# Gated cross-attention block followed by a softmax-routed mixture of experts

A Trainium2 kernel in raw Bass, and a series of changes to it. Each change is traced through the code, then its result is given.

The kernel runs one hand-synchronised program per engine inside an `nc.Block()`, and counting semaphores give the order between the programs. Attention is computed over blocks of token tiles with a row maximum, and the expert phase then runs `SPANS` = 2 spans of 512 tokens, each in `FU` units of 128 hidden columns. For each expert `pe` accumulates its output in one of the two banks of `MPAIR`, and the vector engine adds the bias and multiplies by the routing weight in `scale_output`, into `acc` for expert 0 and otherwise into one of two `y_r` slots. Pool adds the slots into `acc`; `pe` transposes the sum into a `UB` bank, and the vector engine applies the gate and the residual to form `result`. In the last span the last two experts bypass Pool: `pe` transposes their `y_r` slots directly, the final one in two parts, and `sync` and the scalar engine store the two parts.

## The inputs

The reference program's inputs, by name, type and shape:

~~~text
x: float32 [1, 1024, 128]
ctx_768: float32 [1, 6404, 96]
g_xattn: float32 [1]
g_ffn: float32 [1]
L0_xattn_Wq: float32 [128, 128]
L0_xattn_bq: float32 [128]
L0_xattn_Wk: float32 [96, 128]
L0_xattn_bk: float32 [128]
L0_xattn_Wv: float32 [96, 128]
L0_xattn_bv: float32 [128]
L0_ffn_W1: float32 [8, 128, 512]
L0_ffn_b1: float32 [8, 512]
L0_ffn_W2: float32 [8, 512, 128]
L0_ffn_b2: float32 [8, 128]
L0_ffn_Wr: float32 [128, 8]
L0_ffn_br: float32 [8]
~~~

## The kernel

This version passes the check below. Parts that the changes do not touch are left out, as marked.

~~~python
from contextlib import ExitStack
import concourse.bass as bass
from concourse import mybir
F32 = mybir.dt.float32
F32R = mybir.dt.float32r
ALU = mybir.AluOpType
ACT = mybir.ActivationFunctionType
AX = mybir.AxisListType
P = 128
BANK = 512
BLOCK_TILES = [2, 3, 3]
NB = len(BLOCK_TILES)
FIRST_TILE = [sum(BLOCK_TILES[:b]) for b in range(NB)]
SPANS = 2
TRANSPOSE_GROUP = 8
LAG = 2
P_RING = 3
H_LAG = 3
H_RING = 4
W_RING = 2
EPS = 1e-5
STEPS = ["u_copy", "project", "gate", "residual", "stats", "normalize", "turn", "split", "logits", "shift",
         "compare", "exp", "rank", "weights", "pick", "share", "turn_r", "copy_r"]
POST_ATTENTION = dict(zip(STEPS, [3, 5, 5, 6, 7, 9, 12, 13, 14, 15, 16, 17, 17, 18, 19, 20, 23, 24]))
POST_EXPERTS = dict(zip(STEPS, [2, 4, 5, 6, 7, 9, 12, 13, 14, 15, 16, 18, 18, 20, 22, 23, 25, 26]))
def attention_experts(nc, x, ctx, g_xattn, g_ffn, wq, bq, wk, bk, wv, bv, w1, b1, w2, b2, wr, br, out):
    _, NTOK, D = x.shape
    _, NKEY, C = ctx.shape
    HID = wq.shape[1]
    E, _, H = w1.shape
    NT = NTOK // P
    FULL = NKEY // P
    TAIL = NKEY - FULL * P
    NC = FULL + 1
    CA = C + 1
    NG = -(-NC // TRANSPOSE_GROUP)
    UNITS = -(-NC // 2)
    HC = H // P
    FU = E * HC
    SPAN_TILES = NT // SPANS
    SPAN = SPAN_TILES * P
    SCALE = float(HID) ** -0.5
    MAXN = max(BLOCK_TILES) * P
    assert D == P and HID == P and sum(BLOCK_TILES) == NT and TAIL > 0 and C == 96 and SPAN <= BANK
    BLOCKS_FOR = [NB - 1 if (s + 1) * SPAN_TILES <= FIRST_TILE[-1] else NB for s in range(SPANS)]
# ... lines 46 to 49 left out
    def group_chunks(g):
        return range(g * TRANSPOSE_GROUP, min((g + 1) * TRANSPOSE_GROUP, NC))
    def unit_chunks(i):
        return range(2 * i, min(2 * i + 2, NC))
    NMAX = -(-NKEY // BANK)
    SLOTS = [[(t, w * BANK, min(BANK, NKEY - w * BANK), w) for w in range(NMAX) for t in range(n)]
             for n in BLOCK_TILES]
    SLOTS_BEFORE = [sum(len(s) for s in SLOTS[:b]) for b in range(NB)]
    MAX_ROW_UNIT = UNITS - 2
    def slots_at(b, i):
        if b + 1 == NB or i >= MAX_ROW_UNIT - 2:
            return []
        n = len(SLOTS[b + 1])
        return range(i * n // (MAX_ROW_UNIT - 2), (i + 1) * n // (MAX_ROW_UNIT - 2))
    def split_unit(e):
        last_chunk = ((e + 1) * H - 1) // C
        return last_chunk // 2
    with ExitStack() as stack:
        def sb(name, shape, dt=F32):
            return stack.enter_context(nc.sbuf_tensor(name, shape, dt))
        def sem(name):
            return stack.enter_context(nc.semaphore(name))
# ... lines 72 to 88 left out
        NROW = E * HC + E
# ... lines 90 to 138 left out
        r_dram = nc.dram_tensor("routing", [E, NTOK], F32).ap()
        ps = stack.enter_context(nc.psum_tensor("ps", [P, 8, BANK], F32))
        SPAIR = [ps[:, 0:2, :], ps[:, 2:4, :]]
        MPAIR = ps[:, 4:6, :]
        UB = [ps[:, 6, :], ps[:, 7, :]]
# ... lines 144 to 152 left out
        x_turned, x_copied = sem("x_turned"), sem("x_copied")
        q_made, q_copied, qk_made, qk_copied, q_lo_ready = sem("q_made"), sem("q_copied"), sem("qk_made"), sem("qk_copied"), sem("q_lo_ready")
        ctx_turned, ctxT_hi_ready, ctxT_f_ready, ctxT_lo_ready = sem("ctx_turned"), sem("ctxT_hi_ready"), sem("ctxT_f_ready"), sem("ctxT_lo_ready")
        ctx_hi_ready, ctx_lo_ready = sem("ctx_hi_ready"), sem("ctx_lo_ready")
        max_scores, max_reduced, nmax_ready, max_row, row_ready = sem("max_scores"), sem("max_reduced"), sem("nmax_ready"), sem("max_row"), sem("row_ready")
        scores_ready, ex_ready, lo_ready, ex_used = sem("scores_ready"), sem("ex_ready"), sem("lo_ready"), sem("ex_used")
        u_copied, projected, resid_ready, logits_ready, soft_in, exp_ready = sem("u_copied"), sem("projected"), sem("resid_ready"), sem("logits_ready"), sem("soft_in"), sem("exp_ready")
        xT_lo_ready, routed_ready, r_turned, r_copied = sem("xT_lo_ready"), sem("routed_ready"), sem("r_turned"), sem("r_copied")
        w_hi_ready, w_lo_ready = sem("w_hi_ready"), sem("w_lo_ready")
        h_made, h_ready, h_lo_ready, h_used = sem("h_made"), sem("h_ready"), sem("h_lo_ready"), sem("h_used")
        r_stored, y_scaled, y_added = sem("r_stored"), sem("y_scaled"), sem("y_added")
        r_b_in = [sem("r_b_in0"), sem("r_b_in1")]
        sum_turned, y_turned, result_ready = sem("sum_turned"), sem("y_turned"), sem("result_ready")
        dve_step = sem("dve_step")
        def width(b):
            return BLOCK_TILES[b] * P
        def tiles(b):
            return slice(FIRST_TILE[b], FIRST_TILE[b] + BLOCK_TILES[b])
        def span(b):
            return slice(FIRST_TILE[b] * P, (FIRST_TILE[b] + BLOCK_TILES[b]) * P)
        Q_STEPS = {(b, step): 3 * (b - 1) + k for b in range(1, NB) for k, step in enumerate(("turn", "q", "qk"))}
        assert max(Q_STEPS.values()) < NG
        def flat(pair):
            return pair.rearrange("p k n -> p (k n)")
        assert POST_ATTENTION["copy_r"] < UNITS
        TURN_UNIT = 8
        assert POST_EXPERTS["copy_r"] < FU
        def half_tiles(k):
            return slice(k * SPAN_TILES, (k + 1) * SPAN_TILES)
        END_PARTS = 2
        END_TILES = SPAN_TILES // END_PARTS
        def last_tiles(part):
            start = (SPANS - 1) * SPAN_TILES + part * END_TILES
            return slice(start, start + END_TILES)
        def half(k):
            return slice(k * SPAN, (k + 1) * SPAN)
        def step_at(b, i, name):
            return (POST_ATTENTION if b < NB - 1 else POST_EXPERTS)[name] == i
        def bank_of_hidden(u):
            return ps[:, u % 4, :]
        def ex_pair(buf, slot, chunks, n):
            return buf[:, slot, 0:len(chunks) * n].rearrange("p (k n) -> p k n", n=n)
        def hid(buf, u):
            return buf[:, :, :].rearrange("p r n -> p (r n)")[:, (u % H_RING) * SPAN:(u % H_RING + 1) * SPAN]
        block = stack.enter_context(nc.Block())
        @block.sync
        def _(sync):
            sync.dma_start(tok[:, :, :], xv).then_inc(x_in, 16)
            sync.dma_start(wk_sb[0:C, :], wk).then_inc(small_in, 16)
            sync.dma_start(wk_sb[C:CA, :], bk.rearrange("(a h) -> a h", a=1)).then_inc(small_in, 16)
            for g in range(NG):
                js = group_chunks(g)
                whole = min(js[-1] + 1, FULL)
                sync.dma_start(raw[:, js[0]:whole, :], ctxv[:, js[0]:whole, :]).then_inc(ctx_in[g], 16)
            sync.wait_ge(pad_zeroed, 1)
            sync.dma_start(raw[0:TAIL, FULL, :], ctx[0, FULL * P:NKEY, :]).then_inc(ctx_in[NG - 1], 16)
            sync.dma_start(wv_sb[0:C, 0:HID], wv).then_inc(w_consts_in, 16)
            sync.dma_start(wv_sb[C:CA, 0:HID], bv.rearrange("(a h) -> a h", a=1)).then_inc(w_consts_in, 16)
            sync.dma_start(wr_sb[:, :], wr).then_inc(w_consts_in, 16)
            sync.dma_start(br_sb[:, :], br.rearrange("(a e) -> a e", a=1).partition_broadcast(P)).then_inc(w_consts_in, 16)
            sync.dma_start(gates[:, 0:1], g_xattn.rearrange("(a e) -> a e", a=1).partition_broadcast(P)).then_inc(w_consts_in, 16)
            sync.dma_start(gates[:, 1:2], g_ffn.rearrange("(a e) -> a e", a=1).partition_broadcast(P)).then_inc(w_consts_in, 16)
            sync.dma_start(rows[0:E * HC, :], b1.rearrange("e (c p) -> (e c) p", p=P)).then_inc(w_consts_in, 16)
            sync.dma_start(rows[E * HC:NROW, :], b2).then_inc(w_consts_in, 16)
            for e in range(E):
                if e >= W_RING:
                    sync.wait_ge(w_lo_ready, e - W_RING + 1)
                slot, landed = w_raw[:, e % W_RING, :, :], w_in[e % W_RING]
                sync.dma_start(slot[:, 0, :], w1[e]).then_inc(landed, 16)
                sync.dma_start(slot[:, 1, :].rearrange("p (c d) -> p c d", d=D),
                               w2[e].rearrange("(c p) d -> p c d", p=P)).then_inc(landed, 16)
            def fetch_routing(k, e):
                sync.wait_ge(r_stored, 16 * BLOCKS_FOR[k])
                if k * E + e >= 2:
                    sync.wait_ge(y_scaled, k * E + e - 1)
                row = r_dram[e:e + 1, half(k)].partition_broadcast(P).rearrange("p a n -> p (a n)")
                sync.dma_start(r_b[:, e % 2, :], row).then_inc(r_b_in[e % 2], 16)
            for k in range(SPANS):
                for e in range(E):
                    fetch_routing(k, e)
                    if k and e == TURN_UNIT // HC:
                        sync.wait_ge(result_ready, k)
                        sync.dma_start(outv[:, half_tiles(k - 1), :], result[:, half_tiles(k - 1), :]).then_inc(out_done, 16)
            sync.wait_ge(result_ready, SPANS)
            sync.dma_start(outv[:, last_tiles(0), :], result[:, last_tiles(0), :]).then_inc(out_done, 16)
            sync.wait_ge(out_done, 16 * (SPANS + 1))
        @block.gpsimd
        def _(pool):
            steps = [0]
            def step(ins):
                steps[0] += 1
                ins.then_inc(pool_step, 1)
                pool.wait_ge(pool_step, steps[0])
            step(nc.gpsimd.memset(ident[:, :], 0.0))
            nc.gpsimd.affine_select(out=ident[:, :], in_=ident[:, :], compare_op=ALU.not_equal, fill=1.0,
                                    base=0, pattern=[[-1, P]], channel_multiplier=1).then_inc(ident_ready, 1)
            nc.gpsimd.memset(raw[:, FULL, :], 0.0).then_inc(pad_zeroed, 1)
            step(nc.gpsimd.memset(minus_half[:, :], -0.5))
            def inverse_deviation(k):
                which, b = k // NB, k % NB
                pool.wait_ge(var_ready, k + 1)
                nc.gpsimd.tensor_tensor(rstd[:, which, tiles(b)], veps[:, which, tiles(b)],
                                        minus_half[:, tiles(b)], ALU.pow).then_inc(rstd_ready, 1)
# ... lines 256 to 285 left out
            nc.gpsimd.affine_select(out=earlier[:, :, :], in_=earlier[:, :, :], compare_op=ALU.is_gt, fill=0.0,
                                    base=0, pattern=[[1, E], [-1, E]], channel_multiplier=0).then_inc(earlier_ready, 1)
            for b in range(NB - 1):
                inverse_deviation(NB + b)
            def add_output(k, e):
                if e:
                    pool.wait_ge(y_scaled, k * E + e + 1)
                    if e > 1:
                        pool.wait_ge(y_added, k * (E - 1) + e - 1)
                    nc.gpsimd.tensor_tensor(acc[:, half(k)], acc[:, half(k)], y_r[:, e % 2, :],
                                            ALU.add).then_inc(y_added, 1)
            for e in range(E):
                pool.wait_ge(w_hi_ready, e + 1)
                nc.gpsimd.tensor_tensor(w1_lo[:, e * H:(e + 1) * H], w_raw[:, e % W_RING, 0, :],
                                        w1_hi[:, e * H:(e + 1) * H].bitcast(F32), ALU.subtract)
                nc.gpsimd.tensor_tensor(w2_lo[:, e, :, :].rearrange("p c d -> p (c d)"),
                                        w_raw[:, e % W_RING, 1, :],
                                        w2_hi[:, e, :, :].rearrange("p c d -> p (c d)").bitcast(F32),
                                        ALU.subtract).then_inc(w_lo_ready, 1)
            for k in range(SPANS):
                for e in range(E if k < SPANS - 1 else E - 2):
                    if k == 0 and e == 1:
                        inverse_deviation(2 * NB - 1)
                    add_output(k, e)
        @block.scalar
        def _(act):
            act.dma_start(wq_sb[:, :], wq).then_inc(small_in, 16)
            act.dma_start(bq_sb[:, :], bq.rearrange("(h a) -> h a", a=1)).then_inc(small_in, 16)
            act.preload_act_table(ACT.Exp)
            act.wait_ge(small_turned, 1)
            nc.scalar.copy(wkT[:, :], UB[1][:, 0:CA]).then_inc(small_copied, 1)
            def copy_ctxT(g):
                js = group_chunks(g)
                w = len(js) * P
                rows_ = CA if g + 1 < NG else C
                act.wait_ge(ctx_turned, g + 1)
                if g == 0:
                    act.wait_ge(psum_ones, 1)
                nc.scalar.copy(ctxT_hi[0:rows_, js[0] * P:js[0] * P + w],
                               flat(SPAIR[g % 2])[0:rows_, 0:w]).then_inc(ctxT_hi_ready, 1)
                if g >= 2:
                    act.wait_ge(ctxT_lo_ready, g - 1)
                half = g % 2 * TRANSPOSE_GROUP * P
                nc.scalar.copy(ctxT_f[0:C, half:half + w], flat(SPAIR[g % 2])[0:C, 0:w]).then_inc(ctxT_f_ready, 1)
            def copy_ctx(g):
                js = group_chunks(g)
                act.wait_ge(ctx_in[g], 16 if js[-1] < FULL else 32)
                nc.scalar.copy(ch[:, js[0]:js[-1] + 1, 0:C], raw[:, js[0]:js[-1] + 1, :]).then_inc(ctx_hi_ready, 1)
            def copy_x(b):
                act.wait_ge(x_turned, b + 1)
                nc.scalar.copy(xT[:, span(b)], UB[0][:, 0:width(b)]).then_inc(x_copied, 1)
            def copy_q(b):
                act.wait_ge(q_made, b + 1)
                nc.scalar.activation(qT[:, 0:width(b)], UB[1][:, 0:width(b)], ACT.Identity,
                                     bias=bq_sb[:, :]).then_inc(q_copied, 1)
            def copy_qk(b):
                act.wait_ge(qk_made, b + 1)
                nc.scalar.activation(q_f[:, span(b)], UB[0][0:CA, 0:width(b)], ACT.Copy, scale=SCALE)
                nc.scalar.activation(q_hi[:, span(b)], UB[0][0:CA, 0:width(b)], ACT.Copy,
                                     scale=SCALE).then_inc(qk_copied, 1)
# ... lines 346 to 363 left out
            def post(b, i):
                n = width(b)
                if step_at(b, i, "u_copy"):
                    act.wait_ge(ex_used, (b + 1) * UNITS)
                    nc.scalar.copy(u_sb[:, 0:n], UB[b % 2][0:CA, 0:n]).then_inc(u_copied, 1)
                if step_at(b, i, "turn"):
                    act.wait_ge(x_turned, NB + b + 1)
                    nc.scalar.copy(xT[:, span(b)], UB[b % 2][:, 0:n])
                    nc.scalar.copy(xT_hi[:, span(b)], UB[b % 2][:, 0:n]).then_inc(x_copied, 1)
                if step_at(b, i, "exp"):
                    act.wait_ge(soft_in, b + 1)
                    nc.scalar.activation(le[:, tiles(b), :], ld[:, tiles(b), :], ACT.Exp).then_inc(exp_ready, 1)
                if step_at(b, i, "copy_r"):
                    act.wait_ge(r_turned, b + 1)
                    nc.scalar.copy(rT[:, span(b)], UB[b % 2][0:E, 0:n]).then_inc(r_copied, 1)
                    act.wait_ge(r_copied, b + 1)
                    act.dma_start(r_dram[:, span(b)], rT[:, span(b)]).then_inc(r_stored, 16)
            for b in range(NB):
                n = width(b)
                for i in range(UNITS):
                    u = b * UNITS + i
                    js = unit_chunks(i)
                    act.wait_ge(scores_ready, u + 1)
                    if u == 0:
                        act.wait_ge(ctxT_lo_ready, NG)
                    if u >= P_RING:
                        act.wait_ge(ex_used, u - P_RING + 1)
                        act.wait_ge(lo_ready, u - P_RING + 1)
                    scores = SPAIR[u % 2][:, 0:len(js), 0:n]
                    nc.scalar.activation(ex_pair(ex, u % P_RING, js, n), scores, ACT.Exp)
# ... lines 394 to 396 left out
            for k in range(SPANS):
                for i in range(FU):
                    u = k * FU + i
                    act.wait_ge(h_made, u + 1)
                    if u >= H_RING:
                        act.wait_ge(h_used, u - H_RING + 1)
                        act.wait_ge(h_lo_ready, u - H_RING + 1)
                    else:
                        act.wait_ge(ex_used, NB * UNITS)
                    src = bank_of_hidden(u)[:, 0:SPAN]
                    nc.scalar.activation(hid(ex, u), src, ACT.Relu, bias=cols[:, i:i + 1])
                    nc.scalar.activation(hid(ex_hi, u), src, ACT.Relu, bias=cols[:, i:i + 1]).then_inc(h_ready, 1)
                    if k == 0:
                        post(NB - 1, u)
            act.wait_ge(result_ready, SPANS - 1 + END_PARTS)
            act.dma_start(outv[:, last_tiles(1), :], result[:, last_tiles(1), :]).then_inc(out_done, 16)
        @block.vector
        def _(dve):
            steps = [0]
            def step(ins):
                steps[0] += 1
                ins.then_inc(dve_step, 1)
                dve.wait_ge(dve_step, steps[0])
            def statistics(which, b):
                for t in range(BLOCK_TILES[b]):
                    last = nc.vector.bn_stats(stats[:, which, FIRST_TILE[b] + t, :], tok[:, FIRST_TILE[b] + t, :])
                step(last)
                for t in range(BLOCK_TILES[b]):
                    last = nc.vector.bn_aggr(mv[:, which, FIRST_TILE[b] + t, :], stats[:, which, FIRST_TILE[b] + t, :])
                step(last)
                nc.vector.tensor_scalar(veps[:, which, tiles(b)], mv[:, which, tiles(b), 1], EPS, None,
                                        ALU.add).then_inc(var_ready, 1)
            def normalize(which, b):
                dve.wait_ge(rstd_ready, which * NB + b + 1)
                for t in range(FIRST_TILE[b], FIRST_TILE[b] + BLOCK_TILES[b]):
                    last = nc.vector.tensor_scalar(norm[:, t, :], tok[:, t, :], mv[:, which, t, 0:1],
                                                   rstd[:, which, t:t + 1], ALU.subtract, ALU.mult)
                last.then_inc(norm_ready, 1)
            def split_q(b):
                dve.wait_ge(qk_copied, b + 1)
                nc.vector.tensor_tensor(q_lo[:, span(b)], q_f[0:C, span(b)], q_hi[0:C, span(b)].bitcast(F32),
                                        ALU.subtract).then_inc(q_lo_ready, 1)
            def reduce_max(b, s):
                t, _, w, place = SLOTS[b][s]
                dve.wait_ge(max_scores, SLOTS_BEFORE[b] + s + 1)
                nc.vector.tensor_reduce(pmax[:, FIRST_TILE[b] + t, place:place + 1], MPAIR[:, s % 2, 0:w], AX.X,
                                        ALU.max).then_inc(max_reduced, 1)
            def finish_max(b):
                dve.wait_ge(max_reduced, SLOTS_BEFORE[b] + len(SLOTS[b]))
                nc.vector.tensor_reduce(nmax[:, tiles(b)], pmax[:, tiles(b), :], AX.X, ALU.max,
                                        negate=True).then_inc(nmax_ready, 1)
            def row_max(b):
                dve.wait_ge(max_row, b + 1)
                nc.vector.tensor_tensor(q_hi[C:CA, span(b)], MPAIR[C:CA, 0, 0:width(b)], q_f[C:CA, span(b)],
                                        ALU.add).then_inc(row_ready, 1)
            nc.vector.memset(flat(SPAIR[0])[C:CA, :], 1.0)
            nc.vector.memset(flat(SPAIR[1])[C:CA, :], 1.0).then_inc(psum_ones, 1)
            dve.wait_ge(x_in, 16)
            statistics(0, 0)
            normalize(0, 0)
# ... lines 457 to 528 left out
            def round_weights(e):
                dve.wait_ge(ex_used, (NB - 1) * UNITS + split_unit(e) + 1)
                dve.wait_ge(w_in[e % W_RING], 32 * (e // W_RING + 1))
                nc.vector.tensor_copy(w1_hi[:, e * H:(e + 1) * H], w_raw[:, e % W_RING, 0, :])
                nc.vector.tensor_copy(w2_hi[:, e, :, :].rearrange("p c d -> p (c d)"),
                                      w_raw[:, e % W_RING, 1, :]).then_inc(w_hi_ready, 1)
            for b in range(NB):
                n = width(b)
                for i in range(UNITS):
                    u = b * UNITS + i
                    js = unit_chunks(i)
                    for s in slots_at(b, i):
                        reduce_max(b + 1, s)
                    dve.wait_ge(ex_ready, u + 1)
                    if u >= P_RING:
                        dve.wait_ge(ex_used, u - P_RING + 1)
                    m = len(js) * n
                    nc.vector.tensor_tensor(ex_lo[:, u % P_RING, 0:m], ex[:, u % P_RING, 0:m],
# ... lines 547 to 554 left out
                    if b:
                        post(b - 1, i)
            def scale_output(k, e, part=0, parts=1):
                w = SPAN // parts
                cut = slice(part * w, (part + 1) * w)
                if part == 0:
                    dve.wait_ge(h_used, k * FU + (e + 1) * HC)
                    dve.wait_ge(r_b_in[e % 2], 16 * (k * E // 2 + e // 2 + 1))
                    if k * (E - 1) + e > 2 and e:
                        dve.wait_ge(y_added, k * (E - 1) + max(e - 2, 0))
                dst = y_r[:, e % 2, cut] if e else acc[:, half(k)]
                nc.vector.scalar_tensor_tensor(out=dst, in0=MPAIR[:, e % 2, cut],
                                               scalar=cols[:, E * HC + e:E * HC + e + 1],
                                               in1=r_b[:, e % 2, cut], op0=ALU.add, op1=ALU.mult).then_inc(y_scaled, 1)
            def finish_span(k):
                dve.wait_ge(y_turned, k + 1)
                src = UB[0][:, 0:SPAN].rearrange("p (t d) -> p t d", d=P)
                nc.vector.scalar_tensor_tensor(out=result[:, half_tiles(k), :], in0=src, scalar=tanh_g[:, 1:2],
                                               in1=tok[:, half_tiles(k), :], op0=ALU.mult, op1=ALU.add).then_inc(result_ready, 1)
            for k in range(SPANS):
                for i in range(FU):
                    u = k * FU + i
                    e = i // HC
                    if u == SPANS * FU - 1:
                        scale_output(k, e - 1)
                    dve.wait_ge(h_ready, u + 1)
                    if u >= H_RING:
                        dve.wait_ge(h_used, u - H_RING + 1)
                    nc.vector.tensor_tensor(hid(ex_lo, u), hid(ex, u), hid(ex_hi, u).bitcast(F32),
                                            ALU.subtract).then_inc(h_lo_ready, 1)
                    if i % HC == H_LAG and e > 0 and u < SPANS * FU - 1:
                        scale_output(k, e - 1)
                    if i == H_LAG and k > 0:
                        scale_output(k - 1, E - 1)
                    if i == TURN_UNIT and k > 0:
                        finish_span(k - 1)
                    if k == 0:
                        post(NB - 1, u)
            for piece, base in enumerate((tok, result)):
                dve.wait_ge(sum_turned, piece + 1)
                src = UB[1 - piece][:, 0:SPAN].rearrange("p (t d) -> p t d", d=P)
                ts = half_tiles(SPANS - 1)
                step(nc.vector.scalar_tensor_tensor(out=result[:, ts, :], in0=src, scalar=tanh_g[:, 1:2],
                                                    in1=base[:, ts, :], op0=ALU.mult, op1=ALU.add))
            for part in range(END_PARTS):
                scale_output(SPANS - 1, E - 1, part, END_PARTS)
            for part in range(END_PARTS):
                dve.wait_ge(y_turned, SPANS + part)
                src = ps[:, part, 0:SPAN // END_PARTS].rearrange("p (t d) -> p t d", d=P)
                ts = last_tiles(part)
                nc.vector.scalar_tensor_tensor(out=result[:, ts, :], in0=src, scalar=tanh_g[:, 1:2],
                                               in1=result[:, ts, :], op0=ALU.mult, op1=ALU.add).then_inc(result_ready, 1)
        @block.tensor
        def _(pe):
            pe.wait_ge(ident_ready, 1)
            pe.wait_ge(small_in, 4 * 16)
            nc.tensor.transpose(UB[1][:, 0:CA], wk_sb[:, :], ident[0:CA, 0:CA]).then_inc(small_turned, 1)
            def turn_ctx(g, part, parts):
                js = group_chunks(g)
                size = -(-len(js) // parts)
                if part == 0:
                    pe.wait_ge(ctx_in[g], 16 if js[-1] < FULL else 32)
                    if g >= 2:
                        pe.wait_ge(ctxT_f_ready, g - 1)
                for k in range(part * size, min((part + 1) * size, len(js))):
                    ins = nc.tensor.transpose(flat(SPAIR[g % 2])[0:C, k * P:(k + 1) * P], raw[:, js[k], :], ident[:, :])
                    if k == len(js) - 1:
                        ins.then_inc(ctx_turned, 1)
            def turn_x(which, b, bank):
                pe.wait_ge(norm_ready, which * NB + b + 1)
                for t in range(BLOCK_TILES[b]):
                    last = nc.tensor.transpose(bank[:, t * P:(t + 1) * P], norm[:, FIRST_TILE[b] + t, :], ident[:, :])
                last.then_inc(x_turned, 1)
            def make_q(b):
                pe.wait_ge(small_copied, 1)
                pe.wait_ge(x_copied, b + 1)
                nc.tensor.matmul(UB[1][:, 0:width(b)], wq_sb[:, :], xT[:, span(b)], start=True, stop=True).then_inc(q_made, 1)
            def make_qk(b):
                pe.wait_ge(q_copied, b + 1)
                nc.tensor.matmul(UB[0][0:CA, 0:width(b)], wkT[:, :], qT[:, 0:width(b)], start=True,
                                 stop=True).then_inc(qk_made, 1)
            def score_for_max(b, s):
                t, key, w, place = SLOTS[b][s]
                ft = FIRST_TILE[b] + t
                if s >= 2:
                    pe.wait_ge(max_reduced, SLOTS_BEFORE[b] + s - 1)
                elif b:
                    pe.wait_ge(row_ready, b)
                nc.tensor.matmul(MPAIR[:, s % 2, 0:w], q_hi[:, ft * P:(ft + 1) * P], ctxT_hi[0:CA, key:key + w],
                                 start=True, stop=True).then_inc(max_scores, 1)
            def turn_max(b):
                pe.wait_ge(nmax_ready, b + 1)
                for t in range(BLOCK_TILES[b]):
                    ft = FIRST_TILE[b] + t
                    last = nc.tensor.matmul(MPAIR[C:CA, 0, t * P:(t + 1) * P], nmax[:, ft:ft + 1], ident[:, :],
                                            start=True, stop=True)
                last.then_inc(max_row, 1)
            turn_x(0, 0, UB[0])
            turn_ctx(0, 0, 1)
# ... lines 654 to 718 left out
            def post(b, i):
                n, nt = width(b), BLOCK_TILES[b]
                bank = UB[b % 2]
                if step_at(b, i, "project"):
                    pe.wait_ge(u_copied, b + 1)
                    pe.wait_ge(column_ready, 1)
                    for t in range(nt):
                        last = nc.tensor.matmul(bank[:, t * (HID + 1):(t + 1) * (HID + 1)], u_sb[:, t * P:(t + 1) * P],
                                                wv_sb[:, :], start=True, stop=True)
                    last.then_inc(projected, 1)
                if step_at(b, i, "turn"):
                    turn_x(1, b, bank)
                if step_at(b, i, "logits"):
                    pe.wait_ge(x_copied, NB + b + 1)
                    for t in range(nt):
                        ft = FIRST_TILE[b] + t
                        last = nc.tensor.matmul(bank[:, t * E:(t + 1) * E], xT[:, ft * P:(ft + 1) * P], wr_sb[:, :],
                                                start=True, stop=True)
                    last.then_inc(logits_ready, 1)
                if step_at(b, i, "turn_r"):
                    pe.wait_ge(routed_ready, b + 1)
                    for t in range(nt):
                        last = nc.tensor.transpose(bank[0:E, t * P:(t + 1) * P], routed[:, FIRST_TILE[b] + t, :],
                                                   ident[:, :])
                    last.then_inc(r_turned, 1)
            for v in range(NB * UNITS + LAG):
                b, i = divmod(v, UNITS)
# ... lines 746 to 755 left out
            def hidden(k, i):
                u = k * FU + i
                if k == 0 and i % HC == 0:
                    pe.wait_ge(w_lo_ready, i // HC + 1)
                if i == 0:
                    pe.wait_ge(xT_lo_ready, BLOCKS_FOR[k])
# ... lines 762 to 766 left out
                nc.tensor.matmul(dst, w1_hi[:, rows_], xT_lo[:, half(k)], start=False, stop=False)
                nc.tensor.matmul(dst, w1_lo[:, rows_], xT_hi[:, half(k)], start=False, stop=True).then_inc(h_made, 1)
            def expert_out(k, i):
                u = k * FU + i
                e, c = divmod(i, HC)
                pe.wait_ge(h_lo_ready, u + 1)
                if c == 0 and k * E + e >= 2:
                    pe.wait_ge(y_scaled, k * E + e - 1)
                dst = MPAIR[:, e % 2, 0:SPAN]
                hi, lo = hid(ex_hi, u), hid(ex_lo, u)
                nc.tensor.matmul(dst, w2_hi[:, e, c, :], hi, start=(c == 0), stop=False)
                nc.tensor.matmul(dst, w2_hi[:, e, c, :], lo, start=False, stop=False)
                nc.tensor.matmul(dst, w2_lo[:, e, c, :], hi, start=False, stop=(c == HC - 1)).then_inc(h_used, 1)
            def turn_sum(k, experts, bank):
                pe.wait_ge(y_added, k * (E - 1) + experts - 1)
                for t in range(SPAN_TILES):
                    ft = k * SPAN_TILES + t
                    last = nc.tensor.transpose(bank[:, t * P:(t + 1) * P], acc[:, ft * P:(ft + 1) * P], ident[:, :])
                last.then_inc(y_turned if experts == E else sum_turned, 1)
            def turn_expert(e, tiles_, bank, done):
                for t in tiles_:
                    at = (t - tiles_[0]) * P
                    last = nc.tensor.transpose(bank[:, at:at + P], y_r[:, e % 2, t * P:(t + 1) * P], ident[:, :])
                last.then_inc(done, 1)
            for v in range(SPANS * FU + H_LAG):
                k, i = divmod(v, FU)
                if k < SPANS:
                    hidden(k, i)
                    if k == 0:
                        post(NB - 1, i)
                    if k > 0 and i == TURN_UNIT:
                        turn_sum(k - 1, E, UB[0])
                if v == SPANS * FU - 1:
                    turn_sum(SPANS - 1, E - 2, UB[1])
                if v == SPANS * FU + H_LAG - 1:
                    pe.wait_ge(y_scaled, SPANS * E - 1)
                    pe.wait_ge(result_ready, SPANS - 1)
                    turn_expert(E - 2, range(SPAN_TILES), UB[0], sum_turned)
                if v >= H_LAG:
                    expert_out(*divmod(v - H_LAG, FU))
            for part in range(END_PARTS):
                pe.wait_ge(y_scaled, SPANS * E + part)
                turn_expert(E - 1, range(part * END_TILES, (part + 1) * END_TILES), ps[:, part, :], y_turned)
_INS = ['x', 'ctx_768', 'g_xattn', 'g_ffn', 'L0_xattn_Wq', 'L0_xattn_bq', 'L0_xattn_Wk', 'L0_xattn_bk',
        'L0_xattn_Wv', 'L0_xattn_bv', 'L0_ffn_W1', 'L0_ffn_b1', 'L0_ffn_W2', 'L0_ffn_b2', 'L0_ffn_Wr',
        'L0_ffn_br']
_OUTS = [((1, 1024, 128), 'float32')]
def kernel(**inputs):
    import numpy as _np
    import concourse.bacc as _bacc
    from concourse import mybir as _mybir
    from concourse.bass_utils import run_bass_kernel_spmd as _run
    nc = _bacc.Bacc("TRN2", target_bir_lowering=False, num_devices=1)
    arrays, args = {}, []
    for name in _INS:
        a = _np.ascontiguousarray(inputs[name])
        arrays[f"in_{name}_dram"] = a
        args.append(nc.dram_tensor(f"in_{name}_dram", a.shape, _mybir.dt.from_np(a.dtype), kind="ExternalInput").ap())
    for i, (shape, dtype) in enumerate(_OUTS):
        dt = _mybir.dt.from_np(_np.dtype(dtype))
        args.append(nc.dram_tensor(f"out_{i}_dram", shape, dt, kind="ExternalOutput").ap())
# ... lines 828 to 832 left out
~~~

## The check

Each version is built for the chip and then run in the instruction-level simulator with its race detector on. The run must end, and the outputs must be finite and agree with the reference within bounds. A version can fail by a data race (a PSUM bank conflict among them), a semaphore race, a deadlock, NaN or inf, wrong values, a read of memory that it has not written, or a refusal by the build. The simulator fills memory that was never written with NaN and refuses most reads of bytes that still belong to an earlier tile.

## Change 1, to the kernel above

~~~diff
--- before.py
+++ after.py
@@ -303,7 +303,7 @@
                                         w2_hi[:, e, :, :].rearrange("p c d -> p (c d)").bitcast(F32),
                                         ALU.subtract).then_inc(w_lo_ready, 1)
             for k in range(SPANS):
-                for e in range(E if k < SPANS - 1 else E - 2):
+                for e in range(E if k < SPANS - 1 else E - 1):
                     if k == 0 and e == 1:
                         inverse_deviation(2 * NB - 1)
                     add_output(k, e)
@@ -575,14 +575,12 @@
                 for i in range(FU):
                     u = k * FU + i
                     e = i // HC
-                    if u == SPANS * FU - 1:
-                        scale_output(k, e - 1)
                     dve.wait_ge(h_ready, u + 1)
                     if u >= H_RING:
                         dve.wait_ge(h_used, u - H_RING + 1)
                     nc.vector.tensor_tensor(hid(ex_lo, u), hid(ex, u), hid(ex_hi, u).bitcast(F32),
                                             ALU.subtract).then_inc(h_lo_ready, 1)
-                    if i % HC == H_LAG and e > 0 and u < SPANS * FU - 1:
+                    if i % HC == H_LAG and e > 0:
                         scale_output(k, e - 1)
                     if i == H_LAG and k > 0:
                         scale_output(k - 1, E - 1)
@@ -590,17 +588,18 @@
                         finish_span(k - 1)
                     if k == 0:
                         post(NB - 1, u)
-            for piece, base in enumerate((tok, result)):
-                dve.wait_ge(sum_turned, piece + 1)
-                src = UB[1 - piece][:, 0:SPAN].rearrange("p (t d) -> p t d", d=P)
-                ts = half_tiles(SPANS - 1)
-                step(nc.vector.scalar_tensor_tensor(out=result[:, ts, :], in0=src, scalar=tanh_g[:, 1:2],
-                                                    in1=base[:, ts, :], op0=ALU.mult, op1=ALU.add))
             for part in range(END_PARTS):
+                if part == 0:
+                    dve.wait_ge(sum_turned, 1)
+                    src = UB[1][:, 0:SPAN].rearrange("p (t d) -> p t d", d=P)
+                    ts = half_tiles(SPANS - 1)
+                    step(nc.vector.scalar_tensor_tensor(out=result[:, ts, :], in0=src, scalar=tanh_g[:, 1:2],
+                                                        in1=tok[:, ts, :], op0=ALU.mult, op1=ALU.add))
                 scale_output(SPANS - 1, E - 1, part, END_PARTS)
             for part in range(END_PARTS):
                 dve.wait_ge(y_turned, SPANS + part)
-                src = ps[:, part, 0:SPAN // END_PARTS].rearrange("p (t d) -> p t d", d=P)
+                w = SPAN // END_PARTS
+                src = UB[part][:, 0:w].rearrange("p (t d) -> p t d", d=P)
                 ts = last_tiles(part)
                 nc.vector.scalar_tensor_tensor(out=result[:, ts, :], in0=src, scalar=tanh_g[:, 1:2],
                                                in1=result[:, ts, :], op0=ALU.mult, op1=ALU.add).then_inc(result_ready, 1)
@@ -783,11 +782,15 @@
                     ft = k * SPAN_TILES + t
                     last = nc.tensor.transpose(bank[:, t * P:(t + 1) * P], acc[:, ft * P:(ft + 1) * P], ident[:, :])
                 last.then_inc(y_turned if experts == E else sum_turned, 1)
-            def turn_expert(e, tiles_, bank, done):
-                for t in tiles_:
-                    at = (t - tiles_[0]) * P
-                    last = nc.tensor.transpose(bank[:, at:at + P], y_r[:, e % 2, t * P:(t + 1) * P], ident[:, :])
-                last.then_inc(done, 1)
+            def turn_last(part):
+                pe.wait_ge(y_scaled, SPANS * E + part)
+                if part == 0:
+                    pe.wait_ge(result_ready, SPANS - 1)
+                for t in range(END_TILES):
+                    cols_ = (part * END_TILES + t) * P
+                    last = nc.tensor.transpose(UB[part][:, t * P:(t + 1) * P], y_r[:, (E - 1) % 2, cols_:cols_ + P],
+                                               ident[:, :])
+                last.then_inc(y_turned, 1)
             for v in range(SPANS * FU + H_LAG):
                 k, i = divmod(v, FU)
                 if k < SPANS:
@@ -796,17 +799,12 @@
                         post(NB - 1, i)
                     if k > 0 and i == TURN_UNIT:
                         turn_sum(k - 1, E, UB[0])
-                if v == SPANS * FU - 1:
-                    turn_sum(SPANS - 1, E - 2, UB[1])
                 if v == SPANS * FU + H_LAG - 1:
-                    pe.wait_ge(y_scaled, SPANS * E - 1)
-                    pe.wait_ge(result_ready, SPANS - 1)
-                    turn_expert(E - 2, range(SPAN_TILES), UB[0], sum_turned)
+                    turn_sum(SPANS - 1, E - 1, UB[1])
                 if v >= H_LAG:
                     expert_out(*divmod(v - H_LAG, FU))
             for part in range(END_PARTS):
-                pe.wait_ge(y_scaled, SPANS * E + part)
-                turn_expert(E - 1, range(part * END_TILES, (part + 1) * END_TILES), ps[:, part, :], y_turned)
+                turn_last(part)
 _INS = ['x', 'ctx_768', 'g_xattn', 'g_ffn', 'L0_xattn_Wq', 'L0_xattn_bq', 'L0_xattn_Wk', 'L0_xattn_bk',
         'L0_xattn_Wv', 'L0_xattn_bv', 'L0_ffn_W1', 'L0_ffn_b1', 'L0_ffn_W2', 'L0_ffn_b2', 'L0_ffn_Wr',
         'L0_ffn_br']
~~~

The change has Pool add expert `E - 2` of the last span into `acc`, transposes that sum once into `UB[1]`, and turns the last expert's parts into `UB[0]` and `UB[1]`. Two things are to be checked: whether `turn_sum`'s wait on `y_added` covers the add of expert `E - 2`, and whether `turn_last` writes each `UB[part]` only after the vector engine has read its earlier contents.

In span 1 Pool calls `add_output` up to `E - 2`. Each add with `e > 1` waits for the one before, and add `e` leaves `y_added` at (E − 1) + e. `turn_sum(SPANS - 1, E - 1, UB[1])` waits for (E − 1) + (E − 1) − 1 = 2E − 3, which is the add of `E - 2`. That add needs `y_scaled` at 2E − 1, given by the loop call at the last unit, where `HC` = 4 makes `i % HC` equal `H_LAG`. Its `h_used` count covers experts up to `E - 2`, whose `expert_out` calls `pe` issues before this `turn_sum`, so no circle forms.

`UB[0]` holds span 0's sum until `finish_span(0)` raises `result_ready` to 1, and `turn_last(0)` waits for `SPANS - 1` = 1. `UB[1]` holds the new sum. The vector engine reads it after `sum_turned` 1, and `step` waits for that read to complete before either `scale_output` part is issued. The parts raise `y_scaled` to 2E and 2E + 1, and `turn_last(part)` waits for 2E + part. `y_turned` then reaches 2 and 3, as the last vector loop expects.

Verdict: it passes the check.

Result: the version passed the check.

## Change 2, on top of change 1

~~~diff
--- before.py
+++ after.py
@@ -234,8 +234,8 @@
                         sync.wait_ge(result_ready, k)
                         sync.dma_start(outv[:, half_tiles(k - 1), :], result[:, half_tiles(k - 1), :]).then_inc(out_done, 16)
             sync.wait_ge(result_ready, SPANS)
-            sync.dma_start(outv[:, last_tiles(0), :], result[:, last_tiles(0), :]).then_inc(out_done, 16)
-            sync.wait_ge(out_done, 16 * (SPANS + 1))
+            sync.dma_start(outv[:, half_tiles(SPANS - 1), :], result[:, half_tiles(SPANS - 1), :]).then_inc(out_done, 16)
+            sync.wait_ge(out_done, 16 * SPANS)
         @block.gpsimd
         def _(pool):
             steps = [0]
~~~

The change makes `sync` store all of `half_tiles(SPANS - 1)` in its final DMA and lowers its last `out_done` wait to `16 * SPANS`, with the scalar engine's store kept. Two things are to be checked: whether `result_ready` at `SPANS` means that every tile of `result` in that store is written, and whether the stores counted in `out_done` are disjoint in `outv` and complete at the final wait.

`finish_span(0)` raises `result_ready` to 1. The last vector loop raises it twice more: part 0 to 2 and part 1 to 3. `sync` waits for `SPANS` = 2, so it is released by part 0, which writes `last_tiles(0)`, tiles 4 and 5. The new store reads `half_tiles(SPANS - 1)`, tiles 4 to 7. Part 1 writes tiles 6 and 7 after its own wait for `y_turned` 3, and `sync` waits for neither that nor count 3. The DMA's read of `result` in those tiles is unordered against part 1's write, and may carry values without the last expert.

The scalar engine still stores `last_tiles(1)`, so two stores write tiles 6 and 7 of `outv` without an order. Three stores add 48 to `out_done`, and the wait for 32 can pass with one in flight; the Trainium skill's page "DMA: Bandwidth & Descriptors" says the engines of each transfer post their increments independently. This second fault comes later, because the scalar store starts at 3 while the read in `sync` is released at 2.

Verdict: it fails with a data race.

Result: the version failed with a data race.

~~~text
RaceCondition: Single-core race (core 0)
READ(norm) without proper synchronization with prior op WRITE(norm) which is DVE instruction #410, but this READ is only synchronized with DVE instructions through #409. The current op is SDMA packets on HWDGE queue of SP (qSPDynamicHW) engines 0,1,2,3,4,5,6,7,8,9,10,11,12,13,14,15 (#52 on engine 0).
Prior Instruction I-2031 : DVE TensorScalarPtr wait:S[y_turned]>=3 out=[dt.float32@norm_set+768:[[1024, 128], [1, 256]]] in=[dt.float32@ps_set+3584:[[4096, 128], [1, 256]], dt.float32@tanh_g_set+1:[[2, 128], [1, 1]], dt.float32@norm_set+768:[[1024, 128], [1, 256]]] op0=AluOpType.mult reverse0=False op1=AluOpType.add reverse1=False apply_transpose=False is_tensor_scalar_addr=False is_scalar_tensor_tensor=True is_tensor_tensor_scan=False negate_second_output=False  update:S[result_ready]++1
[cut]
~~~

## Change 3, to the kernel above

~~~diff
--- before.py
+++ after.py
@@ -303,7 +303,7 @@
                                         w2_hi[:, e, :, :].rearrange("p c d -> p (c d)").bitcast(F32),
                                         ALU.subtract).then_inc(w_lo_ready, 1)
             for k in range(SPANS):
-                for e in range(E if k < SPANS - 1 else E - 2):
+                for e in range(E):
                     if k == 0 and e == 1:
                         inverse_deviation(2 * NB - 1)
                     add_output(k, e)
~~~

The change extends the Pool loop over the last span from `E - 2` experts to all `E`, leaving the tensor and vector engines' ending as it is. Two things are to be checked: whether `acc[:, half(SPANS - 1)]` stays unwritten while `turn_sum(SPANS - 1, E - 2, UB[1])` reads it, and whether the add of expert `E - 1` starts only after both `scale_output` parts have written `y_r`.

`turn_sum(SPANS - 1, E - 2, UB[1])` waits for `y_added` at (E − 1) + (E − 2) − 1 = 2E − 4 and then reads `acc[:, half(SPANS - 1)]` in four transposes. The newly reached add of expert `E - 2` also waits for `y_added` at (E − 1) + (E − 3) = 2E − 4, and for `y_scaled` at 2E − 1. That scaling is issued at the top of unit 2·`FU` − 1 and needs `h_used` at `FU + (E - 1) * HC`. With `HC` = 4 and `H_LAG` = 3, `pe` issues the `expert_out` giving that count one trip before `turn_sum`.

So both sides are released by the same add, and no wait of Pool before that add depends on the transposes: `sum_turned` is awaited only by the vector engine. Pool's write of `acc` is unordered against `turn_sum`'s reads, and expert `E - 2` can be counted twice, since `turn_expert` also turns it.

The add of `E - 1` is a second fault: it starts at `y_scaled` 2E, after part 0 alone, yet reads all 512 columns. It comes later, because it waits for the add of `E - 2`.

Verdict: it fails with a data race.

Result: the version failed with a data race.

~~~text
RaceCondition: Single-core race (core 0)
WRITE(acc) without proper synchronization with prior op READ(acc) which is PE instruction #1506, but this WRITE is only synchronized with PE instructions through #1502.
Prior Instruction I-4065 :  PE Matmult wait:S[y_added]>=12 out=[dt.float32@ps_set+3584:[[4096, 128], [1, 128]]] in=[dt.float32@ident_set:[[128, 128], [1, 128]], dt.float32@acc_set+512:[[1024, 128], [1, 128]]] start_tensor_calc=True stop_tensor_calc=True is_transpose=True tile_size=(128, 128) tile_position=(0, 0) 
Current Instruction I-273 :  PL TensorTensor wait:S[y_added]>=12 out=[dt.float32@acc_set+512:[[1024, 128], [1, 512]]] in=[dt.float32@acc_set+512:[[1024, 128], [1, 512]], dt.float32@y_r_set:[[1024, 128], [1, 512]]] op=AluOpType.add  update:S[y_added]++1
~~~
